# A change to a kernel

A Trainium2 kernel in raw Bass. Each change is traced through the code before it is run; then its result is given, and at the end why.

## The inputs

From the reference program:

~~~python
kernel_name = 'mk_adaln_d2_jaxref_r8_f45a03'
~~~

The reference program's inputs, by name, type and shape:

~~~text
L0_attn_data: float32 [1, 2048, 512]
L0_attn_mask: int32 [512, 512]
L0_attn_weight: float32 [512, 512]
L0_attn_bias: float32 [512]
L0_ffn_gate_w: float32 [1376, 512]
L0_ffn_up_w: float32 [1376, 512]
L0_ffn_down_w: float32 [512, 1376]
L0_ffn_gate_a: float32 [16, 512]
L0_ffn_gate_b: float32 [1376, 16]
L0_ffn_up_a: float32 [16, 512]
L0_ffn_up_b: float32 [1376, 16]
L0_ffn_down_a: float32 [16, 1376]
L0_ffn_down_b: float32 [512, 16]
L0_c: float32 [1, 512]
L0_wmod: float32 [512, 3072]
L1_attn_W_in: float32 [2048, 512]
L1_attn_conv_w: float32 [1024, 4]
L1_attn_conv_b: float32 [1024]
L1_attn_W_x: float32 [64, 1024]
L1_attn_W_dt: float32 [1024, 32]
L1_attn_b_dt: float32 [1024]
L1_attn_A_log: float32 [1024, 16]
L1_attn_D: float32 [1024]
L1_attn_W_out: float32 [512, 1024]
L1_ffn_base_W: float32 [512, 512]
L1_ffn_router_W: float32 [8, 512]
L1_ffn_lora_A: float32 [8, 512, 16]
L1_ffn_lora_B: float32 [8, 16, 512]
L1_c: float32 [1, 512]
L1_wmod: float32 [512, 3072]
~~~

## The kernel

This version passes the check below. Parts that the changes do not touch are left out, as marked.

~~~python
from contextlib import ExitStack
from concourse import mybir
F32 = mybir.dt.float32
F16 = mybir.dt.float16
I32 = mybir.dt.int32
U32 = mybir.dt.uint32
ALU = mybir.AluOpType
ACT = mybir.ActivationFunctionType
X = mybir.AxisListType.X
P = 128
T = 2048
D = 512
KD = D // P
HID = 1376
# ... lines 15 to 17 left out
CH = 256
TT = CH // P
NCH = T // CH
DI = 1024
KI = DI // P
NS = 16
RDT = 32
# ... lines 25 to 29 left out
DG = 4
NDG = KI // DG
AHEAD = 4
STEPS = NDG * NS
LN_EPS = 1e-5
RMS_EPS = 1e-6
DTB_AT = {0: (4, 5), 1: (6, 7)}
YB_AT = {1: (4,), 2: (5,), 3: (6,), 4: (7,)}
GB_AT = {2: (4,), 3: (5, 6), 4: (7,)}
T3_AT = {4: (0,), 5: (1,)}
UB_AT = 6
XT_AT = {7 + m: (m,) for m in range(KI)}
WO_AT = {0: (0,), 1: (1,), 6: (2,), 7: (3,), 9: (4,), 11: (5,), 13: (6,), 15: (7,)}
YA_AT = {17: (0,), 18: (1,), 19: (2,), 20: (3,)}
WX_AT = 20
T4_AT = {20: (0,), 21: (1,)}
GA_AT = {22: (0,), 23: (1,), 27: (2,), 28: (3,)}
RA_AT = 23
TSB_AT = 24
DTA_AT = {25: (0, 1), 26: (2, 3)}
MID_AT = 26
BASE_AT = {24: (0,), 28: (1,), 29: (2,), 30: (3,)}
def hid_rows(m):
    return min(P, HID - m * P)
def value(k, per, j):
    return k * per + (j + 1)
def build(nc, A, out):
    with ExitStack() as ctx:
        def sb(name, shape, dt=F32, c=ctx):
            return c.enter_context(nc.sbuf_tensor(name, shape, dt))
        def ps(name, shape, c):
            return c.enter_context(nc.psum_tensor(name, shape, F32))
# ... lines 62 to 64 left out
        bt_dram = nc.dram_tensor("bt_scratch", (NCH, 1, NS * CH), F32, kind="Internal").ap()
# ... lines 66 to 77 left out
        ident = sb("ident", [P, P])
# ... lines 79 to 86 left out
        W = {"wi_h": wi_h, "wi_l": wi_l, "wo_h": wo_h, "wo_l": wo_l, "ba_h": ba_h, "ba_l": ba_l, "lb_h": lb_h, "lb_l": lb_l,
             "wx_h": wx_h, "wx_l": wx_l, "ra_h": ra_h, "ra_l": ra_l, "ident": ident, "mhalf": mhalf,
             "epsilon": epsilon, "ones": ones, "b_in": b_in, "bb_h": bb_h, "bb_l": bb_l, "rb_h": rb_h, "rb_l": rb_l}
        W.update(sems("const_loaded mhalf_set bias_done"))
        with ExitStack() as layer0:
# ... lines 92 to 95 left out
            u_h = sb("u_h", [P, KD, HID], F16, layer0)
# ... lines 97 to 106 left out
            with ExitStack() as c:
                setup(nc, A, W0, c, sb, ps, sems)
            with ExitStack() as c:
                layer_0(nc, A, x2_dram, W0, c, sb, ps, sems)
        with ExitStack() as c:
            layer_1(nc, A, x2_dram, bt_dram, out, W, c, sb, ps, sems)
def setup(nc, A, W, c, sb, ps, sems):
    SLOTS = 3
# ... lines 115 to 125 left out
    scale = sb("scale", [P, 2, KD], F32, c)
# ... lines 127 to 134 left out
    S = sems("cvec_loaded silu_c_done silu_cb_done wmod_0 wmod_1 wmod_used mod_step mod_done "
             "stage_0 stage_1 stage_2 stage_pre stage_hi stage_lo lora_loaded lora_zero lora_hi lora_split lora_mm blk_loaded bias_mm "
             "mask_sums mask_mm bias_loaded row_step", c)
# ... lines 138 to 170 left out
    before = {3: ((0, 0),), 4: ((0, 1),), 5: ((0, 3),), 6: ((0, 4),), 7: ((0, 2),), 8: ((0, 5),), 9: ((1, 0),), 11: ((1, 1),),
              13: ((1, 2),), 15: ((1, 3),), 16: ((1, 4),), 17: ((1, 5),)}
# ... lines 173 to 184 left out
    def _(sp):
# ... lines 186 to 198 left out
        for n, (kind, _, cols, rows, src, _) in enumerate(pieces):
# ... lines 200 to 216 left out
            if n == 1:
                sp.dma_start(W["ident"][:], A["ident"]).then_inc(W["const_loaded"], 16)
# ... lines 219 to 224 left out
    def _(pe):
# ... lines 226 to 242 left out
        def meet_shift(n):
            kind, no, _, _, _, _ = pieces[n]
            st = stage[:, n % SLOTS]
# ... lines 246 to 288 left out
    def _(act):
        def split_lora(r):
# ... lines 291 to 293 left out
            for j, w in enumerate(lora_widths[r]):
                nc.scalar.activation(lora_s[:, r % 2, j, 0:w], lora_f[:, j, 0:w], ACT.Copy, scale=WS).then_inc(S["lora_hi"], 1)
# ... lines 296 to 317 left out
    def _(dve):
# ... lines 319 to 332 left out
                                            W["ident"][:].unsqueeze(1).to_broadcast([P, tiles, P]), ALU.mult))
# ... lines 334 to 391 left out
        for n in range(N):
# ... lines 393 to 405 left out
            st = stage[0:rows, n % SLOTS, 0:cols]
# ... lines 407 to 436 left out
def products(pe, out, left, right, first=True, last=True):
# ... lines 438 to 443 left out
def layer_0(nc, A, x2_dram, W, c, sb, ps, sems):
    xa = sb("xa", [P, TT, D], F32, c)
# ... lines 446 to 466 left out
    S = sems("x_loaded xb_done stats_done aggr_done veps_done rstd_done norm_done hT_done t_mm t_hi t_lo "
# ... lines 468 to 475 left out
    def _(sp):
        sp.dma_start(xa[:], x_v[0]).then_inc(S["x_loaded"], 16)
        def chunk(k):
            sp.wait_ge(S["t_mm"], value(k, 4, 3))
            sp.dma_start(xa[:], x_v[k + 1]).then_inc(S["x_loaded"], 16)
        def store(k):
            sp.wait_ge(S["x2_done"], value(k, TT, 1))
# ... lines 483 to 489 left out
    def _(pe):
        pe.wait_ge(W["const_loaded"], 16)
        def turn(e):
            for t in range(TT):
                pe.wait_ge(S["norm_done"], e * TT + (t + 1))
                pe.wait_ge(S["t_lo"], e * TT + (t + 1))
                for k in range(KD):
                    tr = pe.transpose(ps_t[:, t, k], xa[:, t, k * P:(k + 1) * P], W["ident"][:])
                tr.then_inc(S["t_mm"], 1)
# ... lines 499 to 547 left out
    def _(act):
        def high(e, ln, dst):
            for t in range(TT):
# ... lines 551 to 555 left out
                op.then_inc(S["hT_done"], 1)
            for t in range(TT):
                act.wait_ge(S["hT_done"], e * TT + (t + 1))
                nc.scalar.activation(dst[:, :, t * P:(t + 1) * P], hT[:, t], ACT.Copy).then_inc(S["t_hi"], 1)
        def silu(k, m):
            rows = hid_rows(m)
            act.wait_ge(S["gu_mm"], value(k, KH, m))
# ... lines 563 to 565 left out
        def hidden_high(k, m):
# ... lines 567 to 570 left out
            nc.scalar.activation(hid_h[0:rows, m], hid[0:rows, m % RING], ACT.Copy).then_inc(S["hid_hi"], 1)
# ... lines 572 to 586 left out
    def _(pool):
# ... lines 588 to 595 left out
        def inv_std(e):
            pool.wait_ge(S["aggr_done"], e * TT + TT)
            nc.gpsimd.tensor_tensor(veps[:], mv[:, :, 1], W["epsilon"][:], ALU.add).then_inc(S["veps_done"], 1)
            pool.wait_ge(S["veps_done"], e + 1)
            nc.gpsimd.tensor_tensor(rstd[:], veps[:], W["mhalf"][:, 0:TT], ALU.pow).then_inc(S["rstd_done"], 1)
        def hidden_low(k, m):
            rows = hid_rows(m)
            pool.wait_ge(S["hid_hi"], value(k, KH, m))
# ... lines 604 to 627 left out
    def _(dve):
# ... lines 629 to 631 left out
        def statistics(e, src):
            for t in range(TT):
                nc.vector.bn_stats(stats[:, t], src[:, t]).then_inc(S["stats_done"], 1)
            for t in range(TT):
                dve.wait_ge(S["stats_done"], e * TT + (t + 1))
                dve.sem_inc(S["met_dve"], 1)
                nc.vector.bn_aggr(mv[:, t], stats[:, t]).then_inc(S["aggr_done"], 1)
# ... lines 639 to 648 left out
        def hidden(k, m):
            rows = hid_rows(m)
            dve.wait_ge(S["sil_done"], value(k, KH, m))
# ... lines 652 to 654 left out
        def add_linear(n, first):
            for t in range(TT):
# ... lines 657 to 664 left out
                nc.vector.tensor_tensor(x1[:, t], scaled[:], xb[:, t], ALU.add).then_inc(S["x1_done"], 1)
                dve.wait_ge(S["x1_done"], n * TT + (t + 1))
        def add_swiglu(k, t, last):
# ... lines 668 to 671 left out
            nc.vector.tensor_tensor(x1r[:, t], scaled[:], x1r[:, t], ALU.add).then_inc(S["x2_done"], 1)
            dve.wait_ge(S["x2_done"], value(k, TT, t))
# ... lines 674 to 705 left out
def layer_1(nc, A, x2_dram, bt_dram, out, W, c, sb, ps, sems):
    xa = sb("xn", [P, TT, D], F32, c)
# ... lines 708 to 718 left out
    a_log = sb("a_log", [P, KI, NS], F32, c)
    a_neg = sb("a_neg", [P, KI, NS], F32, c)
# ... lines 721 to 723 left out
    cv = sb("cv", [P, 2, CH], F32, c)
    th = sb("th", [P, 2, CH], F32, c)
    u = sb("u", [P, KI, CH], F32, c)
    u_h = sb("uu_h", [P, KI, CH], F16, c)
    u_l = sb("uu_l", [P, KI, CH], F16, c)
    h4_h = u_h[:, 0:KD]
    h4_l = u_h[:, KD:2 * KD]
    ssm = sb("ssm", [P, TT, RDT + 2 * NS], F32, c)
    ssn = sb("ssn", [P, TT, RDT + 2 * NS], F32, c)
    c_cur = sb("c_cur", [P, TT, NS], F32, c)
    msq = sb("msq", [P, TT, 3], F32, c)
    mse = sb("mse", [P, TT, 3], F32, c)
    rms = sb("rms", [P, TT, 3], F32, c)
    tsb = sb("tsb", [RDT + NS, CH], F32, c)
    b_all = sb("b_all", [P, NS, CH], F32, c)
    ab = sb("ab", [P, DG, CH], F32, c)
# ... lines 740 to 748 stand in the diff
    y_h = sb("y_h", [P, KI, CH], F16, c)
    y_l = sb("y_l", [P, KI, CH], F16, c)
# ... lines 751 to 762 left out
    w12 = sb("w12", [P, TT, 2], F32, c)
    wd = sb("wd", [P, 2, TT, NE], F32, c)
# ... lines 765 to 771 stand in the diff
    S = sems("w1_loaded taps_done diag_done aexp_done aneg_done zeros_done bgh_done "
             "xa_loaded x3_loaded stats_a aggr_a veps_a rstd_a norm_a "
             "stats_b aggr_b veps_b rstd_b norm_b "
# ... lines 775 to 781 stand in the diff
    b_in = (S["b_0"], S["b_1"], S["b_2"], S["b_3"])
    BQ = NS // 4
# ... lines 784 to 786 left out
    USES = STEPS + NDG
    def use_of_step(s):
# ... lines 789 to 796 stand in the diff
        sp.dma_start(taps_raw[:], A["conv"]).then_inc(S["w1_loaded"], 16)
        sp.dma_start(d_vec[:], A["D"]).then_inc(S["w1_loaded"], 16)
# ... lines 799 to 802 left out
        def load_xa(n):
            sp.dma_start(xa[:], x2_v[n]).then_inc(S["xa_loaded"], 16)
        def spread_b(n, first):
            sp.wait_ge(S["tsb_done"], n + 1)
            sp.dma_start(bt_dram[n].rearrange("a (s t) -> (a s) t", s=NS), tsb[RDT:RDT + NS, :]).then_inc(S["bt_stored"], 16)
            sp.wait_ge(S["bt_stored"], n * 16 + 16)
            for q in range(4):
                if not first:
                    sp.wait_ge(S["dbu_done"], (n - 1) * STEPS + (NS + BQ * q + BQ))
# ... lines 812 to 829 left out
        def store(p):
            sp.wait_ge(S["out_done"], value(p, TT, 1))
# ... lines 832 to 843 left out
    def at_slot(table, s, lag=1):
        return table.get(s - lag, ())
    @block.tensor
    def _(pe):
# ... lines 848 to 852 left out
        def turn_in(n, t, dst, t_mm, norm):
            pe.wait_ge(norm, n * TT + (t + 1))
            for k in range(KD):
                tr = pe.transpose(dst[:, k * P:(k + 1) * P], xa[:, t, k * P:(k + 1) * P], W["ident"][:])
            tr.then_inc(t_mm, 1)
# ... lines 858 to 875 left out
        def gate_tile(n, m):
# ... lines 877 to 880 left out
            elif m < 4:
                pe.wait_ge(S["dt_abs"], value(n, KI, m))
            elif m < 6:
                pe.wait_ge(S["dt_abs"], value(n, KI, m + 2))
# ... lines 885 to 889 left out
        def dt_tile(n, m):
            if m in (0, 1):
                pe.wait_ge(S["gate_th"], value(n, KI, m))
            elif m in (4, 5):
                pe.wait_ge(S["gate_th"], value(n, KI, m - 2))
# ... lines 895 to 908 left out
        def turn_tsb(n):
# ... lines 910 to 912 left out
            for t in range(TT):
                tr = pe.transpose(ps_s[0:RDT + NS, t * P:(t + 1) * P], ssn[:, t, 0:RDT + NS], W["ident"][:])
            tr.then_inc(S["tsb_mm"], 1)
        def convolve(n, m):
            if m % 2:
                return
            take_s(S["tanh_done"], value(n, KI, m))
            pe.wait_ge(S["xw_done"], n * (3 * KI) + (3 * m + 2))
            for tap in range(TAPS):
# ... lines 922 to 949 stand in the diff
        def out_projection(p, q, first):
            t, part = q // 4, q % 4
            if t == 0:
                pe.wait_ge(S["y_lo"], p * KI + 2 * (part + 1))
# ... lines 954 to 959 left out
            ks = range(2 * part, 2 * part + 2)
# ... lines 961 to 972 left out
        def turn_mid(p):
            take_s(S["mid_lo"], p + 1)
            pe.wait_ge(S["mid_done"], p + 1)
            for t in range(TT):
                tr = pe.transpose(ps_s[:, t * P:(t + 1) * P], mid[:, t, :], W["ident"][:])
            tr.then_inc(S["mid_mm"], 1)
        def experts(p, q):
            t, part = q // 2, q % 2
# ... lines 981 to 994 left out
        def iteration(i, p, n, first, second):
            for s in range(STEPS):
                if s == 0:
                    init_acc(i, 0, first)
                if s == UB_AT:
                    init_acc(i, 1, first)
                turn_h(i, s, first)
                for m in DTB_AT.get(s, ()):
                    dt_tile(i, m)
                if p is not None:
                    for m in YB_AT.get(s, ()):
                        turn_y(p, m)
                for m in GB_AT.get(s, ()):
                    gate_tile(i, m)
                if n is not None:
                    for t in T3_AT.get(s, ()):
                        turn_in_a(n, t)
                    for m in at_slot(XT_AT, s):
                        convolve(n, m)
                    for m in XT_AT.get(s, ()):
                        x_tile(n, m, False)
                if p is not None:
                    for q in WO_AT.get(s, ()):
                        out_projection(p, q, second)
                for m in YA_AT.get(s, ()):
                    turn_y(i, m)
                if n is not None and s == WX_AT:
                    wx(n)
                if p is not None:
                    for t in T4_AT.get(s, ()):
# ... lines 1025 to 1077 left out
        for q in range(2 * TT):
            experts(LASTC, q)
    @block.scalar
# ... lines 1081 to 1097 stand in the diff
              .then_inc(hi, 1)
        def x_in(n, m, first):
            act.wait_ge(S["x_mm"], value(n, KI, m))
            if not (first and m < 2):
                act.wait_ge(S["conv_dve"] if m % 2 else S["conv_pe"], n * (KI // 2) + (m // 2))
            nc.scalar.activation(xw[:, m % 2, 0:TAPS - 1], hist[:, m], ACT.Copy).then_inc(S["xw_done"], 1)
            bias = W["b_in"][:, m:m + 1]
            nc.scalar.activation(xw[:, m % 2, TAPS - 1:], ps_m[:, m % 2, 0:CH], ACT.Identity, scale=1.0 / WS, bias=bias)\
# ... lines 1106 to 1121 left out
        def u_high(n, m):
            act.wait_ge(S["u_done"], value(n, KI, m))
            nc.scalar.activation(u_h[:, m], u[:, m], ACT.Copy).then_inc(S["u_hi"], 1)
        def gate_tanh(i, m, first=False):
            act.wait_ge(S["gate_mm"], value(i, KI, m))
# ... lines 1127 to 1130 left out
            nc.scalar.activation(th[:, m % 2], ps_m[:, m % 2, 0:CH], ACT.Tanh, scale=0.5 / WS, bias=b_gh[:, m:m + 1])
            nc.scalar.activation(zb[:, m % 2], ps_m[:, m % 2, 0:CH], ACT.Identity, scale=1.0 / WS,
                                 bias=W["b_in"][:, KI + m:KI + m + 1]).then_inc(S["gate_th"], 1)
# ... lines 1134 to 1142 stand in the diff
            act.wait_ge(S["dt_abs"], n * KI + (g + 1) * DG)
            nc.scalar.activation(ab[:], ab[:], ACT.Exp, scale=-1.0).then_inc(S["dt_exp"], 1)
            act.wait_ge(S["dt_exp"], n * 2 + (g + 1))
            nc.scalar.activation(ab[:], ab[:], ACT.Ln, bias=1.0).then_inc(S["dt_ln"], 1)
        def d_u(n, g):
# ... lines 1148 to 1150 left out
            for j in range(DG):
                m = g * DG + j
# ... lines 1153 to 1158 left out
        def tsb_in(n):
            act.wait_ge(S["tsb_mm"], n + 1)
            nc.scalar.activation(tsb[:], ps_s[0:RDT + NS, 0:CH], ACT.Copy).then_inc(S["tsb_done"], 1)
        def y_high(i, m):
            act.wait_ge(S["y_done"], value(i, KI, m))
            nc.scalar.activation(y_h[:, m], y32[:, m % 2], ACT.Copy).then_inc(S["y_hi"], 1)
        def router_in(p):
            act.wait_ge(S["ra_mm"], p + 1)
            nc.scalar.activation(rl[:].rearrange("p t w -> p (t w)"), ps_o[:, 0:TT * RA], ACT.Copy, scale=1.0 / WS)\
              .then_inc(S["rl_done"], 1)
        def router_exp(p):
            act.wait_ge(S["gap_done"], p + 1)
            nc.scalar.activation(e2[:], gap[:], ACT.Exp).then_inc(S["e2_done"], 1)
        def mid_high(p):
            act.wait_ge(S["mid_mm"], p + 1)
            nc.scalar.activation(mid_h[:].rearrange("p t w -> p (t w)"), ps_s[:, 0:TT * P], ACT.Copy).then_inc(S["mid_hi"], 1)
        def others(i, p, n, first, s):
            for m in at_slot(DTB_AT, s, 2):
                dt_abs(i, m)
            if s == 4:
                dt_log(i, 1)
            if s == 6:
                d_u(i, 1)
            if n is not None and s == 31:
                d_u(n, 0)
            if p is not None:
                for m in at_slot(YB_AT, s, 3):
                    y_high(p, m)
            for m in at_slot(GB_AT, s, 2):
                gate_tanh(i, m)
            if n is not None:
                for t in at_slot(T3_AT, s, 2):
                    high(n, t, S["t3_mm"], S["t3_hi"], h3_h, ps_s)
                for m in at_slot(XT_AT, s, 2):
                    x_in(n, m, False)
                for m in at_slot(XT_AT, s, 4):
                    x_tanh(n, m, False)
                for m in at_slot(XT_AT, s, 6):
                    u_high(n, m)
            for m in at_slot(YA_AT, s, 3):
                y_high(i, m)
            if n is not None and s == WX_AT + 2:
                ssm_in(n)
            if p is not None:
                for t in at_slot(T4_AT, s, 2):
                    high(p, t, S["t4_mm"], S["t4_hi"], h4_h, ps_o)
            if n is not None and s == TSB_AT + 2:
                tsb_in(n)
            if p is not None and s == RA_AT + 2:
                router_in(p)
            if n is not None:
                for m in at_slot(GA_AT, s, 2):
                    gate_tanh(n, m)
                for m in at_slot(DTA_AT, s, 2):
                    dt_abs(n, m)
                if s == 29:
                    dt_log(n, 0)
            if p is not None and s == RA_AT + 3:
                router_exp(p)
            if p is not None and s == MID_AT + 2:
                mid_high(p)
        def iteration(i, p, n, first):
# ... lines 1221 to 1233 stand in the diff
            if m < KI:
                x_in(0, m, True)
# ... lines 1236 to 1256 left out
        for t in range(TT):
            high(LASTC, t, S["t4_mm"], S["t4_hi"], h4_h, ps_o)
# ... lines 1259 to 1262 left out
    def _(pool):
        def db(i, s, first):
            g, st = s // NS, s % NS
            if st % BQ == 0 and g == 0:
                pool.wait_ge(b_in[st // BQ], i * 16 + 16)
# ... lines 1268 to 1275 stand in the diff
            nc.gpsimd.tensor_tensor(veps[:], mv[:, :, 1], W["epsilon"][:], ALU.add).then_inc(ve, 1)
            pool.wait_ge(ve, n + 1)
            nc.gpsimd.tensor_tensor(rstd[:], veps[:], W["mhalf"][:, 0:TT], ALU.pow).then_inc(rs, 1)
        def u_low(n, m):
            pool.wait_ge(S["u_hi"], value(n, KI, m))
            nc.gpsimd.tensor_tensor(u_l[:, m], u[:, m], u_h[:, m], ALU.subtract).then_inc(S["u_lo"], 1)
        def y_low(i, m):
            pool.wait_ge(S["y_hi"], value(i, KI, m))
# ... lines 1284 to 1288 left out
        def dt_u(n, g):
            pool.wait_ge(S["dt_done"], n * 2 + (g + 1))
            grp = slice(g * DG, (g + 1) * DG)
            nc.gpsimd.tensor_tensor(dtu[:, grp], dt[:, grp], u[:, grp], ALU.mult).then_inc(S["dtu_done"], 1)
        def others(i, p, n, first, s):
            if p is not None:
                for m in at_slot(YB_AT, s, 4):
                    y_low(p, m)
            if n is not None and s == 3:
                inv_std(n, S["aggr_a"], S["veps_a"], S["rstd_a"])
            if s == 5:
                dt_u(i, 1)
            if n is not None:
                for m in at_slot(XT_AT, s, 7):
                    u_low(n, m)
            for m in at_slot(YA_AT, s, 4):
                y_low(i, m)
            if p is not None and s == 19:
                inv_std(p, S["aggr_b"], S["veps_b"], S["rstd_b"])
            if n is not None and s == 23:
                rms_pow(n)
            if n is not None and s == 30:
                dt_u(n, 0)
        def iteration(i, p, n, first):
            for s in range(STEPS):
# ... lines 1314 to 1316 left out
            others(i, p, n, first, STEPS - 1)
        inv_std(0, S["aggr_a"], S["veps_a"], S["rstd_a"])
# ... lines 1319 to 1327 left out
        for m in range(DG, KI):
            y_low(LASTC, m)
        inv_std(LASTC, S["aggr_b"], S["veps_b"], S["rstd_b"])
# ... lines 1331 to 1366 stand in the diff
            for t in range(TT):
                nc.vector.bn_stats(stats[:, t], src[:, t]).then_inc(st, 1)
            for t in range(TT):
                dve.wait_ge(st, n * TT + (t + 1))
                dve.sem_inc(S["met_dve"], 1)
                nc.vector.bn_aggr(mv[:, t], stats[:, t]).then_inc(ag, 1)
        def normalise(n, src, rs, norm):
            dve.wait_ge(rs, n + 1)
            for t in range(TT):
                nc.vector.tensor_scalar(xa[:, t], src[:, t], mv[:, t, 0:1], rstd[:, t:t + 1], ALU.subtract, ALU.mult)\
# ... lines 1377 to 1397 left out
        def make_u(n, m):
            dve.wait_ge(S["tanh_done"], value(n, KI, m))
            nc.vector.scalar_tensor_tensor(u[:, m], th[:, m % 2], 1.0, cv[:, m % 2], ALU.add, ALU.mult).then_inc(S["u_done"], 1)
        def make_sg(i, m, first=False):
            dve.wait_ge(S["gate_th"], value(i, KI, m))
            if not first:
                dve.wait_ge(S["y_done"], (i - 1) * KI + (m + 1))
            nc.vector.scalar_tensor_tensor(sg[:, m], th[:, m % 2], 1.0, zb[:, m % 2], ALU.add, ALU.mult).then_inc(S["gate_sg"], 1)
        def dt_add(n, g):
            dve.wait_ge(S["dt_ln"], n * 2 + (g + 1))
            grp = slice(g * DG, (g + 1) * DG)
            nc.vector.scalar_tensor_tensor(dt[:, grp], dt[:, grp], 0.0, ab[:], ALU.max, ALU.add).then_inc(S["dt_done"], 1)
        def mean_squares(n):
            dve.wait_ge(S["ssm_done"], n + 1)
            nc.vector.tensor_tensor(ssn[:], ssm[:], ssm[:], ALU.mult).then_inc(S["sq_done"], 1)
            dve.wait_ge(S["sq_done"], n + 1)
            nc.vector.tensor_reduce(msq[:, :, 0:1], ssn[:, :, 0:RDT].unsqueeze(2), X, ALU.add).then_inc(S["ms_done"], 1)
            nc.vector.tensor_reduce(msq[:, :, 1:3], ssn[:, :, RDT:].rearrange("p t (b s) -> p t b s", b=2), X, ALU.add)\
              .then_inc(S["ms_done"], 1)
            dve.wait_ge(S["ms_done"], n * 2 + 2)
            nc.vector.tensor_scalar(mse[:, :, 0:1], msq[:, :, 0:1], 1.0 / RDT, RMS_EPS, ALU.mult, ALU.add).then_inc(S["me_done"], 1)
            nc.vector.tensor_scalar(mse[:, :, 1:3], msq[:, :, 1:3], 1.0 / NS, RMS_EPS, ALU.mult, ALU.add).then_inc(S["me_done"], 1)
        def rms_apply(n):
            dve.wait_ge(S["rms_done"], n + 1)
            nc.vector.tensor_tensor(ssn[:, :, 0:RDT], ssm[:, :, 0:RDT], rms[:, :, 0:1].to_broadcast([P, TT, RDT]), ALU.mult)\
              .then_inc(S["ssn_done"], 1)
            nc.vector.tensor_tensor(ssn[:, :, RDT:].rearrange("p t (b s) -> p t b s", b=2),
                                    ssm[:, :, RDT:].rearrange("p t (b s) -> p t b s", b=2),
                                    rms[:, :, 1:3].unsqueeze(3).to_broadcast([P, TT, 2, NS]), ALU.mult).then_inc(S["ssn_done"], 1)
        def make_y(i, m, first):
            dve.wait_ge(S["y_mm"], value(i, KI, m))
# ... lines 1429 to 1432 left out
        def add_out_projection(p, t):
            dve.wait_ge(S["wo_mm"], value(p, TT, t))
            dve.wait_ge(S["x3_loaded"], p * 16 + 16)
            nc.vector.scalar_tensor_tensor(x3[:, t], ps_o[:], 1.0 / WS, x3[:, t], ALU.mult, ALU.add).then_inc(S["x3_done"], 1)
# ... lines 1437 to 1448 left out
        def weigh(p):
            dve.wait_ge(S["e2_done"], p + 1)
            nc.vector.tensor_scalar(e2p[:], e2[:], 1.0, None, ALU.add).then_inc(S["e2p_done"], 1)
# ... lines 1452 to 1464 left out
            nc.vector.tensor_tensor(wd[:, 0], wd[:, 0], wd[:, 1], ALU.add).then_inc(S["wd_done"], 1)
# ... lines 1466 to 1473 left out
        def add_experts(p, t):
            dve.wait_ge(S["base_mm"], value(p, TT, t))
            nc.vector.scalar_tensor_tensor(x3[:, t], ps_o[:], 1.0 / WS, x3[:, t], ALU.mult, ALU.add).then_inc(S["out_done"], 1)
        def iteration(i, p, n, first, second):
            for s in range(STEPS):
                scans(i, s, first)
                if s == 0 and not first:
                    add_state(i - 1, STEPS - 1)
                if s == 0:
                    keep_c(i, first)
                if s == 1:
                    start_acc(i, 0, first)
                if s == UB_AT + 1:
# ... lines 1487 to 1493 stand in the diff
                    for m in at_slot(YB_AT, s):
                        make_y(p, m, False)
                if n is not None and s == 1:
                    dve.wait_ge(S["xa_loaded"], n * 16 + 16)
                    statistics(n, xa, S["stats_a"], S["aggr_a"])
                if n is not None and s == 2:
                    normalise(n, xa, S["rstd_a"], S["norm_a"])
                for m in at_slot(GB_AT, s, 2):
                    make_sg(i, m, first)
                if n is not None:
                    for t in at_slot(T3_AT, s):
                        low(n, t, S["t3_hi"], S["t3_lo"], h3_h, h3_l, ps_s)
                    for m in at_slot(XT_AT, s, 4):
                        make_u(n, m)
                    for m in at_slot(XT_AT, s, 2):
                        convolve(n, m, False)
                if p is not None and s == 8:
                    add_out_projection(p, 0)
                if p is not None and s == 16:
                    add_out_projection(p, 1)
                if p is not None and s == 17:
                    dve.wait_ge(S["x3_done"], p * TT + TT)
                    statistics(p, x3, S["stats_b"], S["aggr_b"])
                if p is not None and s == 18:
                    normalise(p, x3, S["rstd_b"], S["norm_b"])
                for m in at_slot(YA_AT, s):
                    make_y(i, m, first)
                if n is not None:
                    for m in at_slot(GA_AT, s, 2):
                        make_sg(n, m)
                if n is not None and s == WX_AT + 2:
                    mean_squares(n)
                if n is not None and s == WX_AT + 3:
                    rms_apply(n)
                if p is not None:
                    for t in at_slot(T4_AT, s):
                        low(p, t, S["t4_hi"], S["t4_lo"], h4_h, h4_l, ps_o)
                if p is not None and s == RA_AT + 1:
                    choose(p)
                if p is not None and s == RA_AT + 2:
                    weigh(p)
                if n is not None and s == 29:
                    dt_add(n, 0)
                if p is not None and s == MID_AT + 1:
                    mid_low(p)
                if p is not None:
# ... lines 1540 to 1546 stand in the diff
        nc.vector.tensor_scalar(taps[:], taps_raw[:], 0.5, None, ALU.mult).then_inc(S["taps_done"], 1)
        dve.wait_ge(S["taps_done"], 1)
        for m in range(0, KI, 2):
            for tap in range(TAPS):
                nc.vector.tensor_scalar(diag_t[:, m // 2, tap], W["ident"][:], taps[:, m, tap:tap + 1], None, ALU.mult)\
                  .then_inc(S["diag_done"], 1)
        nc.vector.tensor_scalar(b_gh[:], W["b_in"][:, KI:], 0.5, None, ALU.mult).then_inc(S["bgh_done"], 1)
# ... lines 1554 to 1560 stand in the diff
        for t in range(TT):
            low(0, t, S["t3_hi"], S["t3_lo"], h3_h, h3_l, ps_s)
        for m in range(KI):
            convolve(0, m, True)
            make_u(0, m)
        mean_squares(0)
        rms_apply(0)
# ... lines 1568 to 1634 left out
~~~

## The check

Each version is built for the chip and then run in the instruction-level simulator with its race detector on. The run must end, and the outputs must be finite and agree with the reference within bounds. A version can fail by a data race, a semaphore race, a deadlock, NaN or inf, wrong values, a read of memory that it has not written, or a refusal by the build. The simulator fills memory that was never written with NaN and refuses most reads of bytes that still belong to an earlier tile.

## Change 1, to the kernel above

~~~diff
--- before.py
+++ after.py
@@ -740,9 +740,8 @@
     dt = sb("dt", [P, KI, CH], F32, c)
     dtu = sb("dtu", [P, KI, CH], F32, c)
     sg = sb("sg", [P, KI, CH], F32, c)
-    da = sb("da", [P, AHEAD, DG, 1 + CH], F32, c)
-    dbu = sb("dbu", [P, AHEAD, DG, 1 + CH], F32, c)
-    h = sb("h", [P, 2, DG, 1 + CH], F32, c)
+    dbu = sb("dbu", [P, AHEAD, DG, CH], F32, c)
+    h = sb("h", [P, 2, DG, CH], F32, c)
     carry = sb("carry", [P, STEPS, DG], F32, c)
     acc = sb("acc", [P, TT, DI], F32, c)
     y32 = sb("y32", [P, 2, CH], F32, c)
@@ -765,7 +764,8 @@
     mid = y32[:, 0].rearrange("p (t w) -> p t w", w=ER)
     mid_h = sb("mid_h", [P, TT, P], F16, c)
     mid_l = sb("mid_l", [P, TT, P], F16, c)
-    ps_h = ps("ps_h", [P, 2, TT, D], c)
+    ps_a = ps("ps_a", [P, DG, CH], c)
+    ps_h = ps("ps_h", [P, TT, D], c)
     ps_m = ps("ps_m", [P, 2, D], c)
     ps_s = ps("ps_s", [P, D], c)
     ps_o = ps("ps_o1", [P, D], c)
@@ -775,7 +775,7 @@
              "t3_mm t3_hi t3_lo gate_mm gate_th gate_sg x_mm xw_done conv_pe conv_dve conv_step tanh_done u_done u_hi u_lo wx_mm "
              "ssm_done sq_done ms_done me_done rms_done ssn_done tsb_mm tsb_done bt_stored b_0 b_1 b_2 b_3 "
              "du_done dt_mm dt_abs dt_exp dt_ln dt_done dtu_done c_done "
-             "exp_done dbu_done scan_done carry_done hT_done hT_used "
+             "exp_half dbu_done scan_half carry_done hT_done hT_used "
              "y_mm y_done y_hi y_lo wo_mm x3_done t4_mm t4_hi t4_lo ra_mm rl_done "
              "top_done top_at_done at_done gap_done e2_done e2p_done inv_done w1_done w2_done m1_done m2_done wd_done "
              "mid_done mid_mm mid_hi mid_lo base_mm out_done out_stored met_dve met_pe met_pool", c)
@@ -789,8 +789,10 @@
         return s + 1 + (s >= UB_AT)
     def use_of_init(g):
         return g * (UB_AT + 1)
-    def scans_before(i, s):
-        return i * STEPS + (s - AHEAD + 1)
+    def half_at(i, s, half):
+        return (i * STEPS + s) * 2 + (half + 1)
+    def turned_at(i, use, t):
+        return (i * USES + use) * TT + (t + 1)
     block = c.enter_context(nc.Block())
     @block.sync
     def _(sp):
@@ -922,28 +924,27 @@
                 mm = pe.matmul(ps_s[:, 0:CH], diag_t[:, m // 2, tap], xw[:, m % 2, tap:tap + CH], start=(tap == 0),
                                stop=(tap == TAPS - 1))
             mm.then_inc(S["conv_pe"], 1)
-        def h_bank(i, use, first):
-            if not (first and use < 2):
-                pe.wait_ge(S["hT_used"], i * USES + (use - 1))
-            return use % 2
+        def bank_free(i, use, t, first):
+            if not (first and use == 0):
+                pe.wait_ge(S["hT_used"], i * (USES * TT) + (use * TT + t - 1))
         def init_acc(i, g, first):
-            b = h_bank(i, use_of_init(g), first)
             pe.wait_ge(S["du_done"], i * NDG + (g + 1))
             for t in range(TT):
+                bank_free(i, use_of_init(g), t, first)
                 for j in range(DG):
-                    tr = pe.transpose(ps_h[:, b, t, j * P:(j + 1) * P], ab[:, j, t * P:(t + 1) * P], W["ident"][:])
-            tr.then_inc(S["hT_done"], 1)
+                    tr = pe.transpose(ps_h[:, t, j * P:(j + 1) * P], ab[:, j, t * P:(t + 1) * P], W["ident"][:])
+                tr.then_inc(S["hT_done"], 1)
         def turn_h(i, s, first):
-            b = h_bank(i, use_of_step(s), first)
-            pe.wait_ge(S["scan_done"], value(i, STEPS, s))
-            for t in range(TT):
+            pe.wait_ge(S["scan_half"], half_at(i, s, 1))
+            for t in range(TT):
+                bank_free(i, use_of_step(s), t, first)
                 for j in range(DG):
-                    tr = pe.transpose(ps_h[:, b, t, j * P:(j + 1) * P], h[:, s % 2, j, 1 + t * P:1 + (t + 1) * P], W["ident"][:])
-            tr.then_inc(S["hT_done"], 1)
+                    tr = pe.transpose(ps_h[:, t, j * P:(j + 1) * P], h[:, s % 2, j, t * P:(t + 1) * P], W["ident"][:])
+                tr.then_inc(S["hT_done"], 1)
         def turn_y(i, m):
             take_s(S["y_done"], value(i, KI, m))
             if m % DG == 0:
-                pe.wait_ge(S["hT_used"], i * USES + (use_of_step(NS - 1 if m == 0 else STEPS - 1) + 1))
+                pe.wait_ge(S["hT_used"], turned_at(i, use_of_step(NS - 1 if m == 0 else STEPS - 1), TT - 1))
             for t in range(TT):
                 tr = pe.transpose(ps_s[:, t * P:(t + 1) * P], acc[:, t, m * P:(m + 1) * P], W["ident"][:])
             tr.then_inc(S["y_mm"], 1)
@@ -1081,17 +1082,18 @@
     def _(act):
         def exps(i, s, first):
             g, st = s // NS, s % NS
-            if not (first and s < AHEAD):
-                act.wait_ge(S["scan_done"], scans_before(i, s))
-            if not first:
-                act.wait_ge(S["carry_done"], (i - 1) * STEPS + (s + 1))
-            nc.scalar.activation(dbu[:, s % AHEAD, :, 0], carry[:, s, :], ACT.Copy)
             if st == 0:
                 act.wait_ge(S["dt_done"], i * 2 + (g + 1))
-            for j in range(DG):
-                m = g * DG + j
-                ex = nc.scalar.activation(da[:, s % AHEAD, j, 1:], dt[:, m], ACT.Exp, scale=a_neg[:, m, st:st + 1])
-            ex.then_inc(S["exp_done"], 1)
+            for half in range(2):
+                if not (first and s == 0):
+                    act.wait_ge(S["scan_half"], i * (2 * STEPS) + (2 * s + half - 1))
+                for j in (2 * half, 2 * half + 1):
+                    m = g * DG + j
+                    ex = nc.scalar.activation(ps_a[:, j], dt[:, m], ACT.Exp, scale=a_neg[:, m, st:st + 1])
+                ex.then_inc(S["exp_half"], 1)
+        def keep_state(i, s):
+            act.wait_ge(S["scan_half"], half_at(i, s, 1))
+            nc.scalar.activation(carry[:, s, :], h[:, s % 2, :, CH - 1], ACT.Copy).then_inc(S["carry_done"], 1)
         def high(n, t, mm, hi, dst, src):
             act.wait_ge(mm, n * TT + (t + 1))
             nc.scalar.activation(dst[:, :, t * P:(t + 1) * P], src[:].rearrange("p (k q) -> p k q", k=KD), ACT.Copy)\
@@ -1134,9 +1136,9 @@
         def dt_abs(n, m, first=False):
             act.wait_ge(S["dt_mm"], value(n, KI, m))
             if m == DG:
-                act.wait_ge(S["hT_done"], n * USES + 1)
+                act.wait_ge(S["hT_done"], turned_at(n, use_of_init(0), TT - 1))
             if m == 0 and not first:
-                act.wait_ge(S["hT_done"], (n - 1) * USES + (use_of_init(1) + 1))
+                act.wait_ge(S["hT_done"], turned_at(n - 1, use_of_init(1), TT - 1))
             nc.scalar.activation(dt[:, m], ps_m[:, m % 2, 0:CH], ACT.Identity, bias=b_dt[:, m:m + 1])
             nc.scalar.activation(ab[:, m % DG], ps_m[:, m % 2, 0:CH], ACT.Abs, bias=b_dt[:, m:m + 1]).then_inc(S["dt_abs"], 1)
         def dt_log(n, g):
@@ -1221,13 +1223,17 @@
             for s in range(STEPS):
                 exps(i, s, first)
                 if s:
+                    keep_state(i, s - 1)
+                elif not first:
+                    keep_state(i - 1, STEPS - 1)
+                if s:
                     others(i, p, n, first, s - 1)
             others(i, p, n, first, STEPS - 1)
         act.wait_ge(S["w1_loaded"], 16 * 6)
         nc.scalar.activation(a_neg[:], a_log[:], ACT.Exp).then_inc(S["aexp_done"], 1)
         act.wait_ge(S["aneg_done"], 1)
         act.wait_ge(S["bgh_done"], 1)
-        act.wait_ge(S["zeros_done"], 3)
+        act.wait_ge(S["zeros_done"], 2)
         for t in range(TT):
             high(0, t, S["t3_mm"], S["t3_hi"], h3_h, ps_s)
         for m in range(KI + 2):
@@ -1268,8 +1274,8 @@
             if st == 0:
                 pool.wait_ge(S["dtu_done"], i * 2 + (g + 1))
             if not (first and s < AHEAD):
-                pool.wait_ge(S["scan_done"], scans_before(i, s))
-            nc.gpsimd.tensor_tensor(dbu[:, s % AHEAD, :, 1:], dtu[:, g * DG:(g + 1) * DG],
+                pool.wait_ge(S["scan_half"], i * (2 * STEPS) + 2 * (s - AHEAD + 1))
+            nc.gpsimd.tensor_tensor(dbu[:, s % AHEAD], dtu[:, g * DG:(g + 1) * DG],
                                     b_all[:, st, :].unsqueeze(1).to_broadcast([P, DG, CH]), ALU.mult).then_inc(S["dbu_done"], 1)
         def inv_std(n, aggr, ve, rs):
             pool.wait_ge(aggr, n * TT + TT)
@@ -1331,36 +1337,33 @@
     @block.vector
     def _(dve):
         def scans(i, s, first):
-            dve.wait_ge(S["exp_done"], value(i, STEPS, s))
             dve.wait_ge(S["dbu_done"], value(i, STEPS, s))
             if not (first and s < 2):
                 dve.wait_ge(S["carry_done"], i * STEPS + (s - 1))
-            hs, das, dbs = (x.rearrange("p j t -> p (j t)") for x in (h[:, s % 2], da[:, s % AHEAD], dbu[:, s % AHEAD]))
-            nc.vector.tensor_tensor_scan(hs, das, dbs, 0.0, ALU.mult, ALU.add)\
-              .then_inc(S["scan_done"], 1)
+            for half in range(2):
+                dve.wait_ge(S["exp_half"], half_at(i, s, half))
+                for j in (2 * half, 2 * half + 1):
+                    op = nc.vector.tensor_tensor_scan(h[:, s % 2, j], ps_a[:, j], dbu[:, s % AHEAD, j],
+                                                      carry[:, s, j:j + 1], ALU.mult, ALU.add)
+                op.then_inc(S["scan_half"], 1)
         def add_state(i, s):
             g, st, use = s // NS, s % NS, use_of_step(s)
-            dve.wait_ge(S["hT_done"], value(i, USES, use))
-            dve.wait_ge(S["hT_used"], i * USES + use)
-            for t in range(TT):
+            for t in range(TT):
+                dve.wait_ge(S["hT_done"], turned_at(i, use, t))
+                dve.wait_ge(S["hT_used"], i * (USES * TT) + (use * TT + t - 1))
                 part = acc[:, t, g * DG * P:(g + 1) * DG * P]
-                op = nc.vector.scalar_tensor_tensor(part, ps_h[:, use % 2, t], c_cur[:, t, st:st + 1], part,
-                                                    ALU.mult, ALU.add)
-            op.then_inc(S["hT_used"], 1)
-        def keep_state(i, s):
-            dve.wait_ge(S["scan_done"], value(i, STEPS, s))
-            nc.vector.tensor_copy(carry[:, s, :], h[:, s % 2, :, CH]).then_inc(S["carry_done"], 1)
+                nc.vector.scalar_tensor_tensor(part, ps_h[:, t], c_cur[:, t, st:st + 1], part,
+                                               ALU.mult, ALU.add).then_inc(S["hT_used"], 1)
         def start_acc(i, g, first):
             use = use_of_init(g)
-            dve.wait_ge(S["hT_done"], value(i, USES, use))
             if not first:
                 dve.wait_ge(S["y_mm"], (i - 1) * KI + (g + 1) * DG)
             for t in range(TT):
-                cp = nc.vector.tensor_copy(acc[:, t, g * DG * P:(g + 1) * DG * P], ps_h[:, use % 2, t])
-            cp.then_inc(S["hT_used"], 1)
+                dve.wait_ge(S["hT_done"], turned_at(i, use, t))
+                nc.vector.tensor_copy(acc[:, t, g * DG * P:(g + 1) * DG * P], ps_h[:, t]).then_inc(S["hT_used"], 1)
         def keep_c(i, first):
             if not first:
-                dve.wait_ge(S["hT_used"], i * USES)
+                dve.wait_ge(S["hT_used"], i * (USES * TT))
             nc.vector.tensor_copy(c_cur[:], ssn[:, :, RDT + NS:]).then_inc(S["c_done"], 1)
             dve.wait_ge(S["c_done"], i + 1)
         def statistics(n, src, st, ag):
@@ -1487,7 +1490,6 @@
                     start_acc(i, 1, first)
                 if s:
                     add_state(i, s - 1)
-                keep_state(i, s)
                 if s == 3:
                     dt_add(i, 1)
                 if p is not None:
@@ -1540,7 +1542,6 @@
                     for q in at_slot(BASE_AT, s):
                         if q % 2:
                             add_experts(p, q // 2)
-        nc.vector.memset(da[:, :, :, 0], 0.0).then_inc(S["zeros_done"], 1)
         nc.vector.memset(hist[:], 0.0).then_inc(S["zeros_done"], 1)
         nc.vector.memset(carry[:], 0.0).then_inc(S["zeros_done"], 1)
         dve.wait_ge(S["w1_loaded"], 16 * 6)
@@ -1554,7 +1555,7 @@
         dve.wait_ge(S["aexp_done"], 1)
         nc.vector.tensor_scalar(a_neg[:], a_neg[:], -1.0, None, ALU.mult).then_inc(S["aneg_done"], 1)
         dve.wait_ge(S["taps_done"], 1)
-        dve.wait_ge(S["zeros_done"], 3)
+        dve.wait_ge(S["zeros_done"], 2)
         dve.wait_ge(S["xa_loaded"], 16)
         statistics(0, xa, S["stats_a"], S["aggr_a"])
         normalise(0, xa, S["rstd_a"], S["norm_a"])
~~~

### Trace

**Step 1, the hunks in order.**
- Buffers: `da` goes. `dbu` and `h` lose their extra column.
- PSUM: `ps_a` [P, 4, 256] is added, and `ps_h` shrinks from [P, 2, 2, 512] to [P, 2, 512].
- Semaphores: `exp_done` becomes `exp_half` and `scan_done` becomes `scan_half`. The helpers `half_at` and `turned_at` replace `scans_before`.
- PE: `bank_free` replaces `h_bank`, and `hT_done` now rises once per `t`.
- PE: `turn_y` waits through `turned_at`.
- ACT `exps`: writes `ps_a` in halves, each waiting on the scan of the step before. `keep_state` moves to ACT.
- ACT `dt_abs`: its `hT_done` counts are rescaled.
- ACT `iteration`: calls `keep_state(i, s - 1)` after `exps(i, s)`. `zeros_done` is awaited at 2.
- Pool `db`: waits on `scan_half` and writes all of `dbu`.
- DVE: four scans per step, seeded from `carry`. `add_state`, `start_acc` and `keep_c` use per-`t` counts. `keep_state` and the `da` memset go.

**Step 2, PSUM and SBUF space.** `ps_a` is 4·256·4 = 4096 bytes, two banks. `ps_h` is 2·512·4 = 4096 bytes, two banks where it had four. With `ps_m` at two and `ps_s` and `ps_o` at one each, the total is eight, as before. SBUF shrinks.

**Step 3, scan operands.** In `tensor_tensor_scan(h[:, s % 2, j], ps_a[:, j], dbu[:, s % AHEAD, j], carry[:, s, j:j + 1], ...)`, one tensor input is in PSUM and one in SBUF. The Trainium skill's PSUM page allows VectorE at most one PSUM tensor input and does not count pointer scalars, so this is legal. All operands start at partition 0.

**Step 4, who writes `carry` first?** The DVE memset `carry` to zero, and the DVE waits `zeros_done` at 2, the number of memsets left. In a later chunk, `scans(i, s)` waits `carry_done >= i * 32 + (s - 1)`. For i=1, s=0 that is 31, above the 1 needed for slot 0. For s=31 it is 62, above the 32 needed for slot 31. The seed has been written in every case.

**Step 5, can `h` be overwritten too early?** `scans(i, s)` reuses the slot of s-2. The ACT reader is covered by the `carry_done` count, since `keep_state(i, s - 2)` brings it to i·32+s-1. The PE reader is covered because `add_state(i, s - 2)`, earlier on the DVE, waits `hT_done` for both `t`. At i=1, s=0 the earlier `add_state(0, 30)` does the same.

**Step 6, `ps_a` reuse.** `exps(i, s)` half 0 waits 64i+2s-1, which is `half_at(i, s - 1, 0)`. Half 1 waits 64i+2s, which is `half_at(i, s - 1, 1)`. For i=1, s=0 these are 63 and 64, the last two halves of chunk 0. Each half is one bank, so the scan of one half and the exps of the other use different banks.

**Step 7, `ps_h` reuse.** `bank_free` at use 1, t=0 waits `hT_used` 1, which is `start_acc` at t=0. At use 8, t=1 it waits 16, which is use 7, t=1. At i=1, use 0 the waits are 67 and 68, the last pair of chunk 0. `add_state` orders `acc` with 2·use+t-1, the count after the previous use of the same `t`. `keep_c` waits 68i. These counts agree.

**Step 8, is ACT still allowed to run ahead as far as the DVE needs?** Before, `exps(i, s)` waited `scan_done >= i * 32 + s - 3`, so ACT could be several steps ahead. Now `exps(i, s)` cannot finish until `scans(i, s - 1)` has finished. ACT's loop is `exps(i, s)`, `keep_state(i, s - 1)`, `others(i, p, n, first, s - 1)`. Therefore `others(k)` is reached only after `exps(k + 1)`, hence only after `scans(k)`. A DVE wait in step s may rely on ACT `others` up to s. A wait that needs `others(s + 1)` would need `scans(s + 1)`, which stands later in the DVE's own queue.

**Step 9, testing the DVE waits against that.** `make_sg` uses lag 2 on both sides, so it is met. `make_u` and `x_tanh` both have lag 4, also met. `dt_add(n, 0)` and `dt_log(n, 0)` both stand at 29, met.

The other group differs. The DVE has `if s == 3: dt_add(i, 1)`, and ACT has `if s == 4: dt_log(i, 1)`. `dt_add` waits `dt_ln >= i * 2 + 2`, and only `nc.scalar.activation(ab[:], ab[:], ACT.Ln, bias=1.0).then_inc(S["dt_ln"], 1)` raises that semaphore in the printed lines.

**Step 10, running chunk 0 by hand.**
- DVE steps 0 to 2 run their scans as ACT supplies `exps` 0 to 2. The DVE waits there, `start_acc` and `add_state`, are fed by PE.
- DVE step 3: `scans(0, 3)` brings `scan_half` to 8. `add_state(0, 2)` follows. Then `dt_add(0, 1)` waits `dt_ln >= 2`.
- ACT, loop s=4: `exps(0, 4)` waits 7 and 8, both met. `keep_state(0, 3)` waits 8, met. `others(3)` runs `dt_abs` for m = 6, 7.
- ACT, loop s=5: `exps(0, 5)` half 0 waits `scan_half >= 2 * 5 + 0 - 1 = 9`, the first half of `scans(0, 4)`.
- `scans(0, 4)` stands behind `dt_add(0, 1)` on the DVE. `dt_log(0, 1)` stands in `others(4)`, behind `exps(0, 5)` on ACT.

Each engine waits on the other. In the old version `exps(0, 5)` needed only `scan_done >= 2`, which breaks the cycle.

**Step 11, could the left-out prologue supply the second `dt_ln`?** It is unseen, but `dt_log(i, 1)` runs unguarded in chunk 0. Its `dt_exp` wait of n·2+2 and the group-1 `dt_abs` calls at `DTB_AT` fit only the first group being done earlier. With only the first group done there, in any later chunk i the count 2i+2 would be met in the same place; the cycle does rest on that.

**Step 12, remaining places.** `low` at `T3_AT` lag 1 stands against ACT's `high` at lag 2, and has the same one-step shape. Likewise `choose` at 24 stands against `router_in` at 25. Their waits are partly left out. Pool still has its four-step slack: `db(0, 4)` waits `scan_half >= 2`.

**Step 13, weighing.** The space, operand, reuse and count checks close. The cycle in chunk 0 at DVE step 3 holds on every schedule, since both queues are in order. No race appears in the printed lines before it. The forecast is a hang, with the DVE at `dt_ln >= 2` and ACT at `scan_half >= 9`.

Verdict before the run: it deadlocks (chance of passing: 3 in 100).

### Result

The version deadlocked.

~~~text
DeadlockException: Deadlock detected!
simulate(): machine quiescent with 40 timeline(s) still parked — deadlock:
  core 0 I-2285: parked on SemWait { wait: SyncWait { sync_type: semaphore, id: 195, ant_name: Some("tsb_done"), wait_mode: sem_ge_imm, wait_value: Some(2), wait_reg: None }, receive_overhead_ns: 0 }
  core 0 I-2740: parked on SemWait { wait: SyncWait { sync_type: semaphore, id: 176, ant_name: Some("gate_th"), wait_mode: sem_ge_imm, wait_value: Some(5), wait_reg: None }, receive_overhead_ns: 29 }
  core 0 I-6449: parked on SemWait { wait: SyncWait { sync_type: semaphore, id: 211, ant_name: Some("scan_half"), wait_mode: sem_ge_imm, wait_value: Some(9), wait_reg: None }, receive_overhead_ns: 8 }
~~~

## Trying a fix

Step 10 found this fault: `scan_half` at 9 is ACT in `exps(0, 5)` half 0. `gate_th` at 5 is likely PE's `gate_tile(0, 6)`, starved by the same unreached `others(4)`. Calling `others(s)` after `exps(s)` also cures step 12's places.

~~~diff
--- before.py
+++ after.py
@@ -1227,7 +1227,5 @@
                 elif not first:
                     keep_state(i - 1, STEPS - 1)
-                if s:
-                    others(i, p, n, first, s - 1)
-            others(i, p, n, first, STEPS - 1)
+                others(i, p, n, first, s)
         act.wait_ge(S["w1_loaded"], 16 * 6)
         nc.scalar.activation(a_neg[:], a_log[:], ACT.Exp).then_inc(S["aexp_done"], 1)
~~~

ACT `others(k)` now needs only `scans(k - 1)`, so the DVE in step s can wait for `others(s + 1)`, as `dt_add`, `low`, `choose`, `weigh` and `mid_low` do. The new risk is that `exps(s + 1)` now waits behind `others(s)`. The printed waits there reach back to DVE step s or earlier, so no cycle shows. Counts and space are unchanged. Left-out waits, and a race that the hang hid, remain the doubt. Chance of passing: 84 in 100.

The patched version passed the check.

The run confirms that calling `others(i, p, n, first, s)` in loop s ends the deadlock and that no race hid behind it, in the simulator (not run on a chip). This cures the fault without an added wait. It gives up issuing `exps(s + 1)` ahead of `others(s)`; the halves and the four scans stay. That `low`, `choose` and `mid_low` wait for `others(s + 1)` is likely, a guess at left-out bodies.

## Why change 1 failed

With ACT queueing `others(k)` behind `exps(k + 1)`, a DVE wait in step s could be met by ACT `others` up to s and no further, save that at s = 30 `others(31)` was within reach too. This follows from the two loops and the one-step lead that `ps_a` leaves ACT. Before the change, `exps(0, 5)` needed only `scan_done` >= 2, so ACT had slack of several steps. The Trainium skill's PSUM page calls the ScalarE and VectorE queues strict FIFO, so a chip would hang too (not run).

The trace in hindsight. The forecast of a hang was right. Steps 8 to 10 decided it, with the counts 8, 2 and 9 recounting correctly. The message leaves the `dt_ln` wait to elimination.

Step 8 is too general at the end of a chunk: `others(31)` follows `others(30)` with no `exps` between, so it needs only `scans(i, 30)`; the argument at step 3 does not use that case. Step 10 leaves the `xa_loaded` wait of DVE step 1 and the `rstd_a` wait of `normalise` in step 2 off its list; the first is raised by SP and the second by Pool, not by PE.

Step 11 rested on the left-out prologue; the result fits its reading.

Step 12 named further pairs, `low` at `T3_AT` and `choose`, with waits partly left out. It did not list `weigh` at 25 against `router_exp` at 26, whose `e2_done` wait is printed. Nor did it list `low` at `T4_AT` against `high`, or `mid_low` at 27 against `mid_high` at 28; the bodies of `low` and `mid_low` are left out. The patched version keeps all these positions and makes `others(s + 1)` reachable from DVE step s, which covers these pairs together.

To carry over. When a change shortens how far one in-order engine may run ahead of another, recompute for each wait which iteration of the producer it needs, and check that this iteration does not need work queued behind that wait.
